# A change to a kernel

A Trainium2 kernel in raw Bass. Each change is traced through the code before it is run; then its result is given, and at the end why.

## The inputs

From the reference program:

~~~python
kernel_name = 'mk_vit_tower_d2_tok_img768_r4_bd6747'
~~~

The reference program's inputs, by name, type and shape:

~~~text
x: float32 [16, 3, 96, 96]
L0_tok_ln_gamma: float32 [3840]
L0_tok_ln_beta: float32 [3840]
L0_tok_W: float32 [192, 3840]
L0_tok_b: float32 [192]
L0_attn_Wqkv: float32 [576, 192]
L0_attn_Wproj: float32 [192, 192]
L0_attn_bproj: float32 [192]
L0_attn_s_q: float32 []
L0_attn_s_k: float32 []
L0_attn_s_v: float32 []
L0_attn_s_attn: float32 []
L0_attn_s_after: float32 []
L0_ffn_router_w: float32 [192, 8]
L0_ffn_router_b: float32 [8]
L0_ffn_w1: float32 [8, 192, 512]
L0_ffn_w2: float32 [8, 192, 512]
L0_ffn_w3: float32 [8, 512, 192]
L1_attn_ln1_w: float32 [192]
L1_attn_ln1_b: float32 [192]
L1_attn_ln2_w: float32 [192]
L1_attn_ln2_b: float32 [192]
L1_attn_in_proj_w: float32 [902, 192]
L1_attn_conv_w: float32 [512, 4]
L1_attn_conv_b: float32 [512]
L1_attn_dt_bias: float32 [6]
L1_attn_A_log: float32 [6]
L1_attn_D_skip: float32 [6]
L1_attn_ssm_norm_w: float32 [384]
L1_attn_out_proj_w: float32 [192, 384]
L1_attn_fc1_w: float32 [768, 192]
L1_attn_fc2_w: float32 [192, 384]
L1_ffn_router_w: float32 [8, 192]
L1_ffn_Wg: float32 [8, 768, 192]
L1_ffn_Wu: float32 [8, 768, 192]
L1_ffn_Wd: float32 [8, 192, 768]
~~~

## The kernel

This version passes the check below. Parts that the changes do not touch are left out, as marked.

~~~python
from contextlib import ExitStack
import numpy as np
import concourse.bass as bass
from concourse import mybir
ALU = mybir.AluOpType
ACT = mybir.ActivationFunctionType
F32 = mybir.dt.float32
BF16 = mybir.dt.bfloat16
I32 = mybir.dt.int32
U32 = mybir.dt.uint32
AX = mybir.AxisListType
P = 128
IMGS, CH, SIDE, PATCH = 16, 3, 96, 16
GRID = SIDE // PATCH
NTOK = GRID * GRID
T = IMGS * NTOK
TT = (T + P - 1) // P
TPAD = TT * P
LAST = T - (TT - 1) * P
D, DH, DM = 192, 96, 2
HB = IMGS // 2 * NTOK
WIN = GRID + 1
NWIN = IMGS * WIN * WIN
NCH = CH * 2 * 4
NALL = NCH + CH * 2
RING = 12
KTOK = PATCH * PATCH * CH * 5
PAIRS = IMGS // 2
HEADS, HD = 12, 16
HH = HEADS // 2
QLO, QHI, AHI = -4.0, 3.0, 7.0
MAGIC = 12582912.0
EPS = 1e-5
E = 8
SSH, SSD, SSN = 6, 64, 64
DI = SSH * SSD
DC = 4
HP = DI // P
SEG = NTOK + DC - 1
M1_TILES = (T + E * (P - 1)) // P
M2_TILES = (2 * T + E * (P - 1)) // P
M1_H, M2_H = 512, 768
WARM_START, WARM_SCORES, WARM_SORTED, WARM_NORM = 20, 6, 9, 12
TILE_BANK = (4, 5, 6, 7, 1)
SUMS = 8
N_CONST = 28
W2 = 2 * HH * NTOK
SEGW = SSH * NTOK
def token_sums(eng, first, src, row, tot, step):
    w = src.rearrange("p y (r x) -> p (y r) x", x=WIN)
    step(eng.tensor_tensor(row.rearrange("p y r x -> p (y r) x"), w[:, :, 0:GRID], w[:, :, 1:WIN], ALU.add))
    r = row.rearrange("p y (b r) x -> p y b (r x)", r=WIN)
    t = tot[:, 0:T].rearrange("p (b n) -> p b n", n=NTOK)
    step(eng.tensor_tensor(t, r[:, 0, :, 0:NTOK], r[:, 0, :, GRID:GRID + NTOK], ALU.add))
    step(eng.tensor_tensor(t, t, r[:, 1, :, 0:NTOK], ALU.add))
    step(eng.tensor_tensor(t, t, r[:, 1, :, GRID:GRID + NTOK], ALU.add))
    for wy in range(2):
        for xh in range(2):
            half = slice(64 * xh, 64 * xh + 64)
            c = src[half, 1 - wy].rearrange("p (b r x) -> p b r x", r=WIN, x=WIN)
            c = c[:, :, wy:wy + GRID, 1 - xh:1 - xh + GRID]
            th = tot[half, 0:T].rearrange("p (b r x) -> p b r x", r=GRID, x=GRID)
            step(eng.tensor_tensor(th, th, c, ALU.add))
def build(nc, A, out):
    with ExitStack() as ctx:
        def sb(name, shape, dt=F32, scope=ctx):
            return scope.enter_context(nc.sbuf_tensor(name, shape, dt))
        ps = ctx.enter_context(nc.psum_tensor("ps", [P, 8, 512], F32))
        def row_of(b, n, parts=P):
            return ps[0:parts, b:b + n, :].rearrange("p b n -> p (b n)")
        def two_halves(b, parts=P):
            return ps[0:parts, b:b + 2, 0:HB]
        def scratch(name, n, dt):
            return nc.dram_tensor(name, (n * P, D), dt, kind="Internal").ap()
        sorted_x = [scratch("sorted_x0", M1_TILES, F32), scratch("sorted_x1", M2_TILES, F32)]
        sorted_y = [scratch("sorted_y0", M1_TILES, BF16), scratch("sorted_y1", M2_TILES, F32)]
        ident = sb("ident", [P, P])
        identb = sb("identb", [P, P], BF16)
        ones = sb("ones", [P, P])
        onesb = sb("onesb", [P, P], BF16)
        earlier = sb("earlier", [P, P], BF16)
# ... lines 82 to 87 left out
        inv_k = sb("inv_k", [P, 1])
        eps_t = sb("eps_t", [P, 1])
        magic_t = sb("magic_t", [P, 1])
        neg_magic = sb("neg_magic", [P, 1])
        zeros = sb("zeros", [P, D])
        ones8 = sb("ones8", [P, E])
        busy = sb("busy", [P, 512], BF16)
        wqkv = sb("wqkv", [DH, DM, 3 * D])
# ... lines 96 to 113 left out
        arena = ExitStack()
# ... lines 115 to 117 left out
        w3 = [sb(f"w3_{i}", [P, M2_H // P, D]) for i in range(2)]
        h = sb("h", [P, TT, D])
        hb = sb("hb", [P, TT, D])
        xn = sb("xn", [P, TT, D])
        xt = sb("xt", [DH, DM, TPAD])
        xtp = sb("xtp", [DH, DM, IMGS, 64])
        st6 = sb("st6", [P, TT, 6])
# ... lines 125 to 142 left out
        pick = sb("pick", [P, 2, TT, E])
        slotf = sb("slotf", [P, 2, TT])
        slot = sb("slot", [P, 2, TT], I32)
        teb = sb("teb", [1, M2_TILES, E])
        tef = sb("tef", [1, M2_TILES])
        te = sb("te", [1, M2_TILES], I32)
        gsum = sb("gsum", [P, TT])
        gate = sb("gate", [P, 2, TT])
        arena = ExitStack()
# ... lines 152 to 160 left out
        tot = sb("tot", [P, 2, TPAD], scope=arena)
# ... lines 162 to 169 left out
        arena = ExitStack()
# ... lines 171 to 178 left out
        pre = sb("pre", [P, 2, W2], scope=arena)
# ... lines 180 to 184 left out
        rsc = sb("rsc", [P, 5], scope=arena)
        c_sc = sb("c_sc", [P, 4], scope=arena)
        arena.close()
        arena = ExitStack()
        xg = sb("xg", [P, M2_TILES, D], scope=arena)
        xgt = sb("xgt", [DH, DM, M2_TILES * P], scope=arena)
        sg = sb("sg", [P, 2, M2_H // 2], scope=arena)
        ht = sb("ht", [P, 2, M2_H // 2], scope=arena)
        ysb = [sb("ysb0", [P, 2, D], BF16, scope=arena), sb("ysb1", [P, 2, D], scope=arena)]
        yg = [sb("yg0", [P, 1, TT, D], BF16, scope=arena), sb("yg1", [P, 2, TT, D], scope=arena)]
        arena.close()
        arena = ExitStack()
# ... lines 197 to 217 left out
        S = {n: ctx.enter_context(nc.semaphore(n)) for n in """
            d_gam d_x0 d_x1 d_x2 d_w0 d_w1 d_w2 d_wu d_att d_ssm d_zero1 d_zero2 d_out
            d_scat1 d_scat2 d_xg0 d_xg1 d_xg2 d_xg3 d_w12a d_w12b d_w3a d_w3b d_ya d_yb d_yg
            g_const g_pad g_sq a_beta g_wout g_hb g_ssm
            v_c v_rs v_top a_cv a_dtr a_ssr v_wug v_weff v_st v_acc v_h v_bn v_mv v_xn v_xt v_qe v_ki v_vi v_pre v_clip v_oi v_ot
            v_var v_v2 v_lg v_oh v_slot v_te v_gt v_ht v_cv v_u v_one v_la g_av v_gm v_mix v_dtx v_ys v_yz
            v_x2 v_fc v_cs
            a_sq a_xp a_s12 a_std a_xt a_qf a_vf a_at a_of a_ot a_ex a_gt a_sg a_y a_cp a_z a_xs a_dt
            a_dec a_ysq a_fc
# ... lines 227 to 230 left out
        d_y = (S["d_ya"], S["d_yb"])
        MOE = (dict(n=M1_TILES, hid=M1_H, k=1, w12=A["m1_w12"], w3=A["m1_w3"], before=0),
               dict(n=M2_TILES, hid=M2_H, k=2, w12=A["m2_w12"], w3=A["m2_w3"], before=M1_TILES))
        N_ATT, N_SSM, N_FIRST = 16 * 7, 16 * 13, 10
        block = ctx.enter_context(nc.Block())
        @block.sync
        def _(sp):
            def load(dst, src, s):
                sp.dma_start(dst, src).then_inc(S[s], 16)
            load(gam[:], A["gam"], "d_gam")
            load(bet[:], A["bet"], "d_gam")
            load(wall[:, NCH:NALL, :], A["w_un"], "d_wu")
            for c in range(CH):
                load(wall[:, 8 * c:8 * c + 8, :], A["w_sh"][:, 8 * c:8 * c + 8, :], f"d_w{c}")
                load(xw[:, c], A["xw"][:, c], f"d_x{c}")
            for dst, name in ((wqkv, "wqkv"), (wproj, "wproj"), (bproj, "bproj"), (scales, "scales"),
                              (tok_b, "tok_b"), (rw[0], "rw1"), (rb1, "rb1")):
                load(dst[:], A[name], "d_att")
            for dst, name in ((rw[1], "rw2"), (inproj, "inproj"), (convw, "convw"), (convb, "convb"),
                              (dskip, "dskip"), (dtb, "dtb"), (alog, "alog"), (normw, "normw"),
                              (outproj, "outproj"), (fc1, "fc1"), (fc2, "fc2"), (ln1, "ln1"), (ln2, "ln2")):
                load(dst[:], A[name], "d_ssm")
            sp.wait_ge(S["g_const"], 1)
            for m in range(2):
                load(sorted_x[m].rearrange("(n p) d -> p n d", p=P),
                     zeros[:].unsqueeze(1).broadcast_to([P, MOE[m]["n"], D]), f"d_zero{m + 1}")
            def experts_io(m):
                r = MOE[m]
                n, hid, before = r["n"], r["hid"], r["before"]
                def expert(j):
                    return sp.value_load(te[0:1, bass.ds(j, 1)], min_val=0, max_val=E - 1)
                def up_weights(e, b):
                    sp.dma_start(w12[b][:, :, 0:2 * hid],
                                 r["w12"][bass.ds(e, 1)].rearrange("e p m n -> (e p) m n")).then_inc(d_w12[b], 16)
                def down_weights(e, b):
                    sp.dma_start(w3[b][:, 0:hid // P, :],
                                 r["w3"][bass.ds(e, 1)].rearrange("e p c n -> (e p) c n")).then_inc(d_w3[b], 16)
                sp.wait_ge(S["v_te"], m + 1)
                for b in range(2):
                    e = expert(b)
                    up_weights(e, b)
                    down_weights(e, b)
                sp.wait_ge(S[f"d_scat{m + 1}"], 16 * TT * r["k"])
                q = n // 4
                for i in range(4):
                    load(xg[:, q * i:q * i + q, :],
                         sorted_x[m].rearrange("(n p) d -> p n d", p=P)[:, q * i:q * i + q, :], f"d_xg{i}")
                with sp.Fori(1, n // 2) as i:
                    for b in range(2):
                        e = expert(i * 2 + b)
                        sp.wait_ge(S["p_gu"], i * 4 + (2 * b - 2 + 2 * before))
                        up_weights(e, b)
                        sp.wait_ge(S["p_y"], i * 2 + (b - 1 + before))
                        down_weights(e, b)
            experts_io(0)
            experts_io(1)
            for t in range(TT):
                rows = P if t < TT - 1 else LAST
                sp.wait_ge(S["v_h"], 4 * TT + 2 * t + 2)
                load(out[t * P:t * P + rows, :], h[0:rows, t, :], "d_out")
            sp.wait_ge(S["d_out"], 16 * TT)
        @block.gpsimd
        def _(pool):
            g = nc.gpsimd
            made = [0]
            def const(ins):
                made[0] += 1
                ins.then_inc(S["g_const"], 1)
                pool.wait_ge(S["g_const"], made[0])
            const(g.memset(zeros[:], 0.0))
            const(g.memset(ones[:], 1.0))
            const(g.memset(inv_k[:], 1.0 / KTOK))
            const(g.memset(eps_t[:], EPS))
# ... lines 304 to 310 left out
            assert made[0] == N_FIRST
            g.memset(xt[:, :, T:TPAD], 0.0).then_inc(S["g_pad"], 1)
            g.memset(xtp[:, :, :, NTOK:64], 0.0).then_inc(S["g_pad"], 1)
            n_sq = [0]
            def step(ins):
                n_sq[0] += 1
                ins.then_inc(S["g_sq"], 1)
                pool.wait_ge(S["g_sq"], n_sq[0])
            pool.wait_ge(S["a_sq"], 2)
            step(g.tensor_tensor(xsq[:, 0], xsq[:, 0], xsq[:, 1], ALU.add))
            pool.wait_ge(S["a_sq"], 3)
            step(g.tensor_tensor(xsq[:, 0], xsq[:, 0], xsq[:, 2], ALU.add))
            token_sums(g, 0, xsq[:, 0], row[:, 1], tot[:, 1], step)
# ... lines 324 to 347 left out
                         allow_small_or_imprecise_dtypes=True))
            const(g.iota(iota_t[:], pattern=[[1, M2_TILES], [0, E]], base=0, channel_multiplier=0,
                         allow_small_or_imprecise_dtypes=True))
            assert made[0] == N_CONST
            pool.wait_ge(S["v_h"], TT)
            g.memset(ki[:, :, :, NTOK:64], 0.0).then_inc(S["g_pad"], 1)
            g.memset(vi[:], 0.0).then_inc(S["g_pad"], 1)
            g.memset(at[:, :, W2:512], 0.0).then_inc(S["g_pad"], 1)
            g.memset(ot[:, :, T:TPAD], 0.0).then_inc(S["g_pad"], 1)
            pool.wait_ge(S["d_att"], N_ATT)
            g.tensor_tensor(hb[:], h[:], bproj[:].unsqueeze(1).broadcast_to([P, TT, D]), ALU.add)\
                .then_inc(S["g_hb"], 1)
            pool.wait_ge(S["d_ssm"], N_SSM)
            g.tensor_tensor(outproj[:], outproj[:], normw[:].unsqueeze(2).broadcast_to([P, HP, D]), ALU.mult)\
                .then_inc(S["g_wout"], 1)
            def experts_io(m):
                r = MOE[m]
                n, before = r["n"], r["before"]
                pool.wait_ge(S["v_slot"], m + 1)
                pool.wait_ge(S["v_xn"], TT * (2 if m == 0 else 6))
                pool.wait_ge(S[f"d_zero{m + 1}"], 16)
                for k in range(r["k"]):
                    for t in range(TT):
                        rows = P if t < TT - 1 else LAST
                        g.indirect_dma_start(
                            sorted_x[m], bass.IndirectOffsetOnAxis(ap=slot[0:rows, k, t:t + 1], axis=0),
                            xn[0:rows, t, :], None).then_inc(S[f"d_scat{m + 1}"], 16)
                with pool.Fori(0, n // 2) as i:
                    for b in range(2):
                        pool.wait_ge(S["a_y"], i * 2 + (b + 1 + before))
                        dst = sorted_y[m].rearrange("(n p) d -> n p d", p=P)[bass.ds(i * 2 + b, 1)]
                        g.dma_start(dst.rearrange("n p d -> (n p) d"), ysb[m][:, b, :]).then_inc(d_y[b], 16)
                for b in range(2):
                    pool.wait_ge(d_y[b], 8 * (n + before))
                for t in range(TT):
                    for k in range(r["k"]):
                        rows = P if t < TT - 1 else LAST
                        g.indirect_dma_start(
                            yg[m][0:rows, k, t, :], None, sorted_y[m],
                            bass.IndirectOffsetOnAxis(ap=slot[0:rows, k, t:t + 1], axis=0))\
                            .then_inc(S["d_yg"], 16)
            experts_io(0)
            pool.wait_ge(S["v_h"], 3 * TT)
            g.memset(xpad[:, :, :, 0:DC - 1], 0.0).then_inc(S["g_ssm"], 1)
            g.memset(xst[:, :, :, NTOK:64], 0.0).then_inc(S["g_ssm"], 1)
            g.memset(bt[:, :, NTOK:64], 0.0).then_inc(S["g_ssm"], 1)
            g.memset(yt[:, :, T:TPAD], 0.0).then_inc(S["g_ssm"], 1)
            g.memset(dtr[:, :, NTOK:64], 0.0).then_inc(S["g_ssm"], 1)
            g.memset(ssr[:, T:TPAD], 0.0).then_inc(S["g_ssm"], 1)
            pool.wait_ge(S["v_la"], 1)
            g.tensor_tensor(av[:].rearrange("p j h n -> p (j h) n"),
                            dtw[:, 1].rearrange("p j h -> p (j h)").unsqueeze(2)
                            .broadcast_to([P, PAIRS * SSH, NTOK]),
                            upto[:].unsqueeze(1).broadcast_to([P, PAIRS * SSH, NTOK]), ALU.mult)\
                .then_inc(S["g_av"], 1)
            pool.wait_ge(S["v_x2"], TT)
            g.tensor_tensor(hb[:], h[:], x2[:], ALU.add).then_inc(S["g_hb"], 1)
            experts_io(1)
        @block.scalar
        def _(act):
# ... lines 408 to 434 left out
            def deviations(i):
                for t in range(TT):
                    act.wait_ge(S["v_mv"], TT * (i - 1) + t + 1)
                    a.activation(std[:, t:t + 1], mv[:, t, 1:2], ACT.Sqrt, bias=eps_t[:])\
                        .then_inc(S["a_std"], 1)
            def transposed(i, padded=False, ln=None):
                act.wait_ge(S["p_tr"], 2 * i - 1)
                act.wait_ge(S["g_pad"], 2)
                src = row_of(0, 2, DH)[:, 0:T]
                dst = xt[:, 0, 0:T]
                if padded:
                    src = src.rearrange("p (b n) -> p b n", n=NTOK)
                    dst = xtp[:, 0, :, 0:NTOK]
                if ln is None:
                    a.copy(dst, src).then_inc(S["a_xt"], 1)
                else:
                    act.wait_ge(S["d_ssm"], N_SSM)
                    a.activation(dst, src, ACT.Identity, bias=ln[:, 1, 0:1],
                                 scale=ln[:, 0, 0:1]).then_inc(S["a_xt"], 1)
# ... lines 454 to 456 left out
            for r in range(4):
# ... lines 458 to 462 left out
                a.activation(qf[:, r, :].rearrange("p (b n) -> p b n", b=2), two_halves(4 + 2 * (r % 2), DH),
                             ACT.Identity,
                             bias=magic_t[0:DH, :], scale=rsc[0:DH, r // 2:r // 2 + 1]).then_inc(S["a_qf"], 1)
            act.wait_ge(S["g_pad"], 6)
            for j in range(PAIRS):
# ... lines 468 to 472 left out
            for q in range(4):
                act.wait_ge(S["p_av"], 2 * q + 2)
                a.activation(of[:, 2 * q:2 * q + 2, :].rearrange("p j d -> p (j d)"), ps[:, q, 0:2 * D],
                             ACT.Identity, bias=magic_t[:], scale=c_sc[:, 1:2]).then_inc(S["a_of"], 1)
            act.wait_ge(S["p_otr"], 1)
            a.copy(ot[:, 0, 0:T].rearrange("p (b n) -> p b n", n=NTOK),
                   ps[0:DH, 4, :].bitcast(BF16).rearrange("p (b n) -> p b n", n=64)[:, :, 0:NTOK])\
                .then_inc(S["a_ot"], 1)
            def experts(m):
                r = MOE[m]
                n, half, before = r["n"], r["hid"] // 2, r["before"]
                deviations(2 if m == 0 else 5)
                transposed(2 if m == 0 else 5)
                act.wait_ge(S["v_lg"], m + 1)
                s = slice(0, E) if m == 0 else slice(0, 1)
                a.activation(ex8[:, :, s], below[:, :, s], ACT.Exp).then_inc(S["a_ex"], 1)
                q = n // 4
# ... lines 490 to 493 left out
                def silu(j, s):
                    act.wait_ge(S["p_gu"], j * 2 + (s + 1 + 2 * before))
                    a.activation(sg[:, s, 0:half], ps[:, 2 * s, 0:half], ACT.Silu).then_inc(S["a_sg"], 1)
                def result(j, b, stored=None):
                    act.wait_ge(S["p_y"], j + (1 + before))
                    if stored is not None:
                        act.wait_ge(d_y[b], stored * 16 + 8 * before)
                    a.copy(ysb[m][:, b, :], ps[:, 4 + b, 0:D]).then_inc(S["a_y"], 1)
                silu(0, 0)
                silu(0, 1)
# ... lines 504 to 574 left out
        def _(dve):
            v = nc.vector
            chain = [0]
            def link(ins):
                chain[0] += 1
                ins.then_inc(S["v_c"], 1)
                dve.wait_ge(S["v_c"], chain[0])
# ... lines 582 to 598 left out
            def step(ins):
                n_st[0] += 1
                ins.then_inc(S["v_st"], 1)
                dve.wait_ge(S["v_st"], n_st[0])
# ... lines 603 to 626 left out
            v.tensor_scalar(var[:], var[:], 0.0, None, ALU.max).then_inc(S["v_var"], 1)
# ... lines 628 to 630 left out
            def embedded(t):
                dve.wait_ge(S["p_ht"], t + 1)
                link(v.scalar_tensor_tensor(out=h[:, t, :], in0=s12[:, 0, :], scalar=negmu[:, t:t + 1],
                                            in1=ps[:, TILE_BANK[t], 0:D], op0=ALU.mult, op1=ALU.add))
                v.scalar_tensor_tensor(out=h[:, t, :], in0=h[:, t, :], scalar=prstd[:, t:t + 1],
                                       in1=s12[:, 1, :], op0=ALU.mult, op1=ALU.add).then_inc(S["v_h"], 1)
            def statistics(i, t, src, between=None):
                v.bn_stats(st6[:, t, :], src[:, t, :]).then_inc(S["v_bn"], 1)
                if between is not None:
                    between()
                dve.wait_ge(S["v_bn"], TT * (i - 1) + t + 1)
                v.bn_aggr(mv[:, t, :], st6[:, t, :]).then_inc(S["v_mv"], 1)
            def layer_norm(i, tile, src, ready, base, stds):
                n_r = TT * (i - 1 if i < 3 else i - 2)
                def reciprocal(t):
                    dve.wait_ge(S["a_std"], stds + t + 1)
                    v.reciprocal(rstd[:, t:t + 1], std[:, t:t + 1]).then_inc(S["v_rs"], 1)
                def normalised(t):
                    dve.wait_ge(S["v_rs"], n_r + t + 1)
                    v.tensor_scalar(xn[:, t, :], src[:, t, :], mv[:, t, 0:1], rstd[:, t:t + 1],
                                    ALU.subtract, ALU.mult).then_inc(S["v_xn"], 1)
# ... lines 652 to 659 left out
            def transposed(i, padded=False, ln=None):
                dve.wait_ge(S["p_tr"], 2 * i)
                dve.wait_ge(S["g_pad"], 2)
                src = row_of(2, 2, DH)[:, 0:T]
                dst = xt[:, 1, 0:T]
                if padded:
                    src = src.rearrange("p (b n) -> p b n", n=NTOK)
                    dst = xtp[:, 1, :, 0:NTOK]
                if ln is None:
                    v.tensor_copy(dst, src).then_inc(S["v_xt"], 1)
                else:
                    dve.wait_ge(S["d_ssm"], N_SSM)
                    v.tensor_scalar(dst, src, ln[:, 0, 1:2], ln[:, 1, 1:2], ALU.mult, ALU.add)\
                        .then_inc(S["v_xt"], 1)
# ... lines 674 to 692 left out
            for i in range(2):
                r = slice(64 * i, 64 * i + 64)
                v.tensor_scalar(vi[r, i], vc[r], QHI, None, ALU.min).then_inc(S["v_vi"], 1)
            dve.wait_ge(S["g_pad"], 6)
            for m in range(DM):
                dve.wait_ge(S["a_qf"], m + 3)
                link(v.tensor_scalar(kc[:, m, :], qf[:, 2 + m, :], MAGIC, QLO, ALU.subtract, ALU.max))
                v.tensor_scalar(ki[:, m, :, 0:NTOK], kc[:, m, :].rearrange("p (b n) -> p b n", n=NTOK),
                                QHI, None, ALU.min).then_inc(S["v_ki"], 1)
            dve.wait_ge(S["v_cs"], 3)
            for j in range(PAIRS):
                dve.wait_ge(S["p_sc"], j + 1)
                if j >= 2:
                    dve.wait_ge(S["a_at"], j - 1)
                v.tensor_scalar(pre[:, j % 2, :], ps[:, 4 + j % 4, 0:W2], c_sc[:, 0:1], rsc[:, 3:4],
                                ALU.mult, ALU.mult).then_inc(S["v_pre"], 1)
                dve.wait_ge(S["v_pre"], j + 1)
                v.tensor_scalar(pre[:, j % 2, :], pre[:, j % 2, :], AHI, MAGIC, ALU.min, ALU.add)\
                    .then_inc(S["v_clip"], 1)
            for q in range(4):
                dve.wait_ge(S["a_of"], q + 1)
                j2 = slice(2 * q, 2 * q + 2)
                link(v.tensor_scalar(oc[:, j2], of[:, j2], MAGIC, QLO, ALU.subtract, ALU.max))
                v.tensor_scalar(oi[:, j2], oc[:, j2], QHI, None, ALU.min).then_inc(S["v_oi"], 1)
            dve.wait_ge(S["p_otr"], 2)
            v.tensor_copy(ot[:, 1, 0:T].rearrange("p (b n) -> p b n", n=NTOK),
# ... lines 719 to 721 left out
            def attended(t):
                dve.wait_ge(S["p_proj"], t + 1)
                v.scalar_tensor_tensor(out=h[:, t, :], in0=ps[:, TILE_BANK[t], 0:D], scalar=scales[:, 4:5],
                                       in1=hb[:, t, :], op0=ALU.mult, op1=ALU.add).then_inc(S["v_h"], 1)
            def experts(m, tile):
                r = MOE[m]
                n, half, before, K = r["n"], r["hid"] // 2, r["before"], r["k"]
                i_ln = 2 if m == 0 else 5
                layer_norm(i_ln, tile, h, "v_h", TT * (1 if m == 0 else 3),
                           TT + 1 if m == 0 else 3 * TT + 4)
# ... lines 732 to 749 left out
                    v.tensor_copy(ohb[:], oh[:, 0]).then_inc(S["v_oh"], 1)
# ... lines 751 to 753 left out
                    v.tensor_tensor(ohb[:], oh[:, 0], oh[:, 1], ALU.add).then_inc(S["v_oh"], 1)
# ... lines 755 to 763 left out
                link(v.tensor_reduce(tef[:, 0:n], teb[:, 0:n, :], AX.X, ALU.add))
                v.tensor_scalar(te[:, 0:n], tef[:, 0:n], float(E - 1), None, ALU.min).then_inc(S["v_te"], 1)
                link(v.tensor_tensor(base_e[:], cum_e[:], tiles_e[:], ALU.subtract))
                link(v.tensor_scalar(base_e[:], base_e[:], float(P), None, ALU.mult))
                link(v.tensor_tensor(rank_b[:], ps[:, 7, 0:TT * E].rearrange("p (t e) -> p t e", e=E),
                                     base_e[:].unsqueeze(1).broadcast_to([P, TT, E]), ALU.add))
                for k in range(K):
                    link(v.tensor_tensor(pick[:, k], rank_b[:], oh[:, k], ALU.mult))
                    link(v.tensor_reduce(slotf[:, k], pick[:, k], AX.X, ALU.add))
                v.tensor_copy(slot[:, 0:K], slotf[:, 0:K]).then_inc(S["v_slot"], 1)
                dve.wait_ge(S["a_ex"], m + 1)
                if K == 1:
# ... lines 776 to 782 left out
                for i in range(4):
                    dve.wait_ge(S["p_gt"], 8 * m + 2 * i + 2)
                    v.tensor_copy(xgt[:, 1, q * i * P:q * (i + 1) * P], ps[0:DH, 5 + 2 * (i % 2), 0:q * P])\
                        .then_inc(S["v_gt"], 1)
                def product(j, s):
                    dve.wait_ge(S["a_sg"], j * 2 + (s + 1 + 2 * before))
                    v.tensor_tensor(ht[:, s, 0:half], sg[:, s, 0:half], ps[:, 2 * s + 1, 0:half], ALU.mult)\
                        .then_inc(S["v_ht"], 1)
                with dve.Fori(0, n // 2) as i:
                    for b in range(2):
                        for s in range(2):
                            product(i * 2 + b, s)
                for t in range(TT):
                    rows = P if t < TT - 1 else LAST
                    dve.wait_ge(S["d_yg"], 16 * (TT * (1 if m else 0) + TT * K))
                    for k in range(K):
                        v.scalar_tensor_tensor(out=h[0:rows, t, :], in0=yg[m][0:rows, k, t, :],
                                               scalar=gate[0:rows, k, t:t + 1], in1=h[0:rows, t, :],
                                               op0=ALU.mult, op1=ALU.add).then_inc(S["v_h"], 1)
                        if K == 2 and k == 0:
                            dve.wait_ge(S["v_h"], 4 * TT + 2 * t + 1)
                    if m == 0:
                        dve.wait_ge(S["v_h"], 2 * TT + t + 1)
                        statistics(3, t, h)
            experts(0, attended)
            dve.wait_ge(S["a_std"], 2 * TT + 2)
            link(v.reciprocal(rstd[:], std[:]))
            link(v.tensor_tensor(var2[:], mv[:, :, 1], rstd[:], ALU.mult))
            v.tensor_tensor(var2[:], var2[:], rstd[:], ALU.mult).then_inc(S["v_v2"], 1)
            dve.wait_ge(S["a_std"], 2 * TT + 3)
            link(v.reciprocal(rstd2[:], std2[:]))
            link(v.tensor_tensor(rstd2[:], rstd2[:], rstd[:], ALU.mult))
            for dst, r in ((xn2, rstd2), (xn, rstd)):
                for t in range(TT):
                    v.tensor_scalar(dst[:, t, :], h[:, t, :], mv[:, t, 0:1], r[:, t:t + 1],
                                    ALU.subtract, ALU.mult).then_inc(S["v_xn"], 1)
            transposed(3, padded=True, ln=ln1)
            v.tensor_scalar(nega[:, 2], alog[:], 88.7, None, ALU.min).then_inc(S["v_u"], 1)
# ... lines 821 to 828 left out
            v.tensor_scalar(dtw[:, 3], dtw[:, 2], 1.0, None, ALU.add).then_inc(S["v_one"], 1)
# ... lines 830 to 846 left out
            v.tensor_scalar(dtw[:, 1], dtw[:, 1], 200.0, -1.0, ALU.min, ALU.mult).then_inc(S["v_la"], 1)
# ... lines 848 to 883 left out
                v.tensor_tensor(yt[:, r, 0:T], yt[:, r, 0:T], zs[:, r, :], ALU.mult).then_inc(S["v_yz"], 1)
            dve.wait_ge(S["a_std"], 2 * TT + 4)
            link(v.reciprocal(rstd2[:], std2[:]))
            def scanned(t):
                dve.wait_ge(S["p_out"], t + 1)
                v.scalar_tensor_tensor(out=x2[:, t, :], in0=ps[:, TILE_BANK[t], 0:D],
                                       scalar=rstd2[:, t:t + 1], in1=xn[:, t, :], op0=ALU.mult, op1=ALU.add)\
                    .then_inc(S["v_x2"], 1)
# ... lines 892 to 899 left out
            def fed_forward(t):
                dve.wait_ge(S["p_f2"], t + 1)
                v.tensor_tensor(h[:, t, :], ps[:, TILE_BANK[t], 0:D], hb[:, t, :], ALU.add)\
                    .then_inc(S["v_h"], 1)
            experts(1, fed_forward)
        @block.tensor
        def _(pe):
            mm = nc.tensor.matmul
            def keep_busy(bank, n):
                for _ in range(n):
                    mm(ps[:, bank, :], busy[:, 0:P], busy[:], start=True, stop=True)
            pe.wait_ge(S["g_const"], N_FIRST)
            keep_busy(0, WARM_START)
            def chunk(n, t):
                return mm(ps[:, TILE_BANK[t], 0:D], xp[:, n % RING, t * P:t * P + P], weff[:, n, :],
                          start=(n == 0), stop=(n == NCH - 1))
# ... lines 916 to 919 left out
                for t in range(TT):
                    ins = chunk(n, t)
                ins.then_inc(S["p_ch"], 1)
            pe.wait_ge(S["v_st"], SUMS + 2)
            pe.wait_ge(S["g_sq"], SUMS + 2)
            for t in range(TT):
                for s in range(2):
                    ins = mm(ps[:, 2, 2 * t + s:2 * t + s + 1], tot[:, s, t * P:t * P + P], inv_k[:],
                             start=True, stop=True)
            ins.then_inc(S["p_st"], 1)
            pe.wait_ge(S["v_weff"], 3 * CH)
            pe.wait_ge(S["a_xp"], NCH)
            for t in range(TT):
                for n in range(NCH - 8, NCH):
                    ins = chunk(n, t)
                ins.then_inc(S["p_ht"], 1)
                if t == 1:
                    for s in range(2):
                        pe.wait_ge(S["v_acc"], 1 if s == 0 else 5)
                        mm(ps[:, 3, s * D:s * D + D], ones[:], acc[:, s, :], start=True, stop=True)\
                            .then_inc(S["p_st"], 1)
            def transposes(i, src, count):
                for t in range(TT):
                    pe.wait_ge(S["v_xn"], count + t + 1)
                    for m in range(DM):
                        ins = nc.tensor.transpose(row_of(2 * m, 2, DH)[:, t * P:t * P + P],
                                                  src[:, t, m * DH:m * DH + DH], ident[:])
                        if t == TT - 1:
                            ins.then_inc(S["p_tr"], 1)
                    keep_busy(TILE_BANK[t % 4], 2)
                pe.wait_ge(S["a_xt"], i)
                pe.wait_ge(S["v_xt"], i)
            def windows(m, b):
                return xtp[:, m, 8 * b:8 * b + 8, 0:NTOK]
            transposes(1, xn, 0)
            pe.wait_ge(S["d_att"], N_ATT)
            for r in range(4):
                if r == 2:
# ... lines 958 to 970 left out
            def scores(j):
                if j == 0:
                    pe.wait_ge(S["a_vf"], 1)
                    keep_busy(0, WARM_SCORES)
                    pe.wait_ge(S["v_qe"], 2 * HH)
                    pe.wait_ge(S["v_ki"], 2)
                    pe.wait_ge(S["a_qf"], 4)
                if j >= 4:
                    pe.wait_ge(S["v_pre"], j - 3)
                for i in range(2):
                    for m in range(DM):
                        ins = mm(ps[64 * i:64 * i + 64, 4 + j % 4, m * HH * NTOK:(m + 1) * HH * NTOK],
                                 ki[:, m, 2 * j + i, :],
                                 qe[:, m, 2 * j + i].rearrange("p h n -> p (h n)"), start=True, stop=True)
                ins.then_inc(S["p_sc"], 1)
            def attend(j):
                if j == 0:
                    pe.wait_ge(S["v_vi"], 2)
                pe.wait_ge(S["a_at"], j + 1)
                for i in range(2):
                    for hh in range(HEADS):
                        ins = mm(ps[64 * i:64 * i + 64, j // 2, (j % 2) * D + hh * HD:(j % 2) * D + (hh + 1) * HD],
                                 at[:, j % 2, hh * NTOK:hh * NTOK + 64], vi[:, i, j, hh * HD:(hh + 1) * HD],
                                 start=True, stop=True)
                ins.then_inc(S["p_av"], 1)
            for j in range(PAIRS + 4):
                if j >= 4:
                    attend(j - 4)
                if j < PAIRS:
                    scores(j)
            for m in range(DM):
# ... lines 1002 to 1048 left out
                def up(j, b, s, wait=True):
                    if s == 0:
                        pe.wait_ge(d_w12[b], (j + (2 - b)) * 8 + 8 * before)
                    if wait:
                        pe.wait_ge(S["v_ht"], j * 2 + (s - 1 + 2 * before))
                    for g in range(2):
                        for c in range(tiles):
                            col = g * hid + (s * tiles + c) * P
                            for m in range(DM):
                                ins = mm(ps[:, 2 * s + g, c * P:c * P + P], w12[b][:, m, col:col + P],
                                         xgt[:, m, bass.ds(j * P, P)], start=(m == 0), stop=(m == 1))
                    ins.then_inc(S["p_gu"], 1)
                def down(j, b, s, wait=True):
                    pe.wait_ge(S["v_ht"], j * 2 + (s + 1 + 2 * before))
                    if s == 0:
                        pe.wait_ge(d_w3[b], (j + (2 - b)) * 8 + 8 * before)
                    if s == 0 and wait:
                        pe.wait_ge(S["a_y"], j + (before - 1))
                    for c in range(tiles):
                        ins = mm(ps[:, 4 + b, 0:D], ht[:, s, c * P:c * P + P], w3[b][:, s * tiles + c, :],
                                 start=(s == 0 and c == 0), stop=(s == 1 and c == tiles - 1))
                    if s == 1:
                        ins.then_inc(S["p_y"], 1)
# ... lines 1072 to 1133 left out
            def token_major(j):
                if j == 1:
                    pe.wait_ge(S["v_gm"], 1)
                if j >= 2:
                    pe.wait_ge(S["v_dtx"], j - 1)
                for r in range(HP):
                    ins = nc.tensor.transpose(ps[:, 6 + j % 2, r * P:r * P + P],
                                              xst[:, r, 2 * j:2 * j + 2, :].rearrange("p i n -> p (i n)"),
                                              ident[:])
                ins.then_inc(S["p_xs"], 1)
# ... lines 1144 to 1200 left out
def _halves(w):
    return w.reshape(DM, DH, -1).transpose(1, 0, 2)
def _chunks(w):
    return w.reshape(-1, P, w.shape[-1]).transpose(1, 0, 2)
def _patch_rows(w):
    n = w.shape[0]
    w = w.reshape(n, 2, 8, 2, 8, 5, CH)
    sh = np.stack([w[..., s, :] for s in (1, 3, 4, 2)])
    sh = sh.transpose(4, 3, 5, 6, 2, 0, 1)
    sh = sh.reshape(P, NCH, n)
    un = w[..., 0, :]
    un = un[:, ::-1, :, ::-1]
    un = un.transpose(3, 2, 4, 5, 1, 0).reshape(P, CH * 2, n)
    return sh, un
def _rows(w):
    return np.broadcast_to(w.reshape(1, -1), (P, w.size))
def kernel(**inputs):
# ... lines 1218 to 1241 left out
    L = "L1_attn_"
# ... lines 1243 to 1256 left out
    for name, arr in a.items():
        arrays["in_" + name] = np.ascontiguousarray(arr)
        aps[name] = nc.dram_tensor("in_" + name, arr.shape, mybir.dt.from_np(arr.dtype),
                                   kind="ExternalInput").ap()
    out = nc.dram_tensor("out_h", (T, D), F32, kind="ExternalOutput").ap()
# ... lines 1262 to 1265 left out
~~~

## The check

Each version is built for the chip and then run in the instruction-level simulator with its race detector on. The run must end, and the outputs must be finite and agree with the reference within bounds. A version can fail by a data race, a semaphore race, a deadlock, NaN or inf, wrong values, a read of memory that it has not written, or a refusal by the build. The simulator fills memory that was never written with NaN and refuses most reads of bytes that still belong to an earlier tile.

## Change 1, to the kernel above

~~~diff
--- before.py
+++ after.py
@@ -40,10 +40,10 @@
 M1_TILES = (T + E * (P - 1)) // P
 M2_TILES = (2 * T + E * (P - 1)) // P
 M1_H, M2_H = 512, 768
-WARM_START, WARM_SCORES, WARM_SORTED, WARM_NORM = 20, 6, 9, 12
+WARM_START, WARM_SCORES, WARM_SORTED, WARM_NORM = 20, 12, 9, 12
 TILE_BANK = (4, 5, 6, 7, 1)
 SUMS = 8
-N_CONST = 28
+N_CONST = 31
 W2 = 2 * HH * NTOK
 SEGW = SSH * NTOK
 def token_sums(eng, first, src, row, tot, step):
@@ -70,10 +70,12 @@
             return ps[0:parts, b:b + n, :].rearrange("p b n -> p (b n)")
         def two_halves(b, parts=P):
             return ps[0:parts, b:b + 2, 0:HB]
-        def scratch(name, n, dt):
-            return nc.dram_tensor(name, (n * P, D), dt, kind="Internal").ap()
-        sorted_x = [scratch("sorted_x0", M1_TILES, F32), scratch("sorted_x1", M2_TILES, F32)]
-        sorted_y = [scratch("sorted_y0", M1_TILES, BF16), scratch("sorted_y1", M2_TILES, F32)]
+        def scratch(name, rows, cols, dt):
+            return nc.dram_tensor(name, (rows, cols), dt, kind="Internal").ap()
+        sorted_x = [scratch("sorted_x0", M1_TILES * P, D + 1, F32),
+                    scratch("sorted_x1", M2_TILES * P, D + 1, F32)]
+        token_y = [scratch("token_y0", TPAD + P, D, BF16),
+                   scratch("token_y1", 2 * TPAD + P, D, F32)]
         ident = sb("ident", [P, P])
         identb = sb("identb", [P, P], BF16)
         ones = sb("ones", [P, P])
@@ -89,7 +91,7 @@
         eps_t = sb("eps_t", [P, 1])
         magic_t = sb("magic_t", [P, 1])
         neg_magic = sb("neg_magic", [P, 1])
-        zeros = sb("zeros", [P, D])
+        blank = sb("blank", [P, 2, D + 1])
         ones8 = sb("ones8", [P, E])
         busy = sb("busy", [P, 512], BF16)
         wqkv = sb("wqkv", [DH, DM, 3 * D])
@@ -118,7 +120,8 @@
         w3 = [sb(f"w3_{i}", [P, M2_H // P, D]) for i in range(2)]
         h = sb("h", [P, TT, D])
         hb = sb("hb", [P, TT, D])
-        xn = sb("xn", [P, TT, D])
+        xn_row = sb("xn_row", [P, TT, D + 1])
+        xn = xn_row[:, :, 0:D]
         xt = sb("xt", [DH, DM, TPAD])
         xtp = sb("xtp", [DH, DM, IMGS, 64])
         st6 = sb("st6", [P, TT, 6])
@@ -186,7 +189,10 @@
         c_sc = sb("c_sc", [P, 4], scope=arena)
         arena.close()
         arena = ExitStack()
-        xg = sb("xg", [P, M2_TILES, D], scope=arena)
+        xn_row2 = sb("xn_row2", [P, TT, D + 1], scope=arena)
+        waited = sb("waited", [P, 2], I32, scope=arena)
+        idt = sb("idt", [P, 2], I32, scope=arena)
+        xg = sb("xg", [P, M2_TILES, D + 1], scope=arena)
         xgt = sb("xgt", [DH, DM, M2_TILES * P], scope=arena)
         sg = sb("sg", [P, 2, M2_H // 2], scope=arena)
         ht = sb("ht", [P, 2, M2_H // 2], scope=arena)
@@ -220,7 +226,7 @@
             d_scat1 d_scat2 d_xg0 d_xg1 d_xg2 d_xg3 d_w12a d_w12b d_w3a d_w3b d_ya d_yb d_yg
             g_const g_pad g_sq a_beta g_wout g_hb g_ssm
             v_c v_rs v_top a_cv a_dtr a_ssr v_wug v_weff v_st v_acc v_h v_bn v_mv v_xn v_xt v_qe v_ki v_vi v_pre v_clip v_oi v_ot
-            v_var v_v2 v_lg v_oh v_slot v_te v_gt v_ht v_cv v_u v_one v_la g_av v_gm v_mix v_dtx v_ys v_yz
+            v_var v_v2 v_lg v_oh v_slot v_te v_gt v_ht v_cv v_u v_one a_xn2 g_id g_idt v_la g_av v_gm v_mix v_dtx v_ys v_yz
             v_x2 v_fc v_cs
             a_sq a_xp a_s12 a_std a_xt a_qf a_vf a_at a_of a_ot a_ex a_gt a_sg a_y a_cp a_z a_xs a_dt
             a_dec a_ysq a_fc
@@ -231,7 +237,7 @@
         d_y = (S["d_ya"], S["d_yb"])
         MOE = (dict(n=M1_TILES, hid=M1_H, k=1, w12=A["m1_w12"], w3=A["m1_w3"], before=0),
                dict(n=M2_TILES, hid=M2_H, k=2, w12=A["m2_w12"], w3=A["m2_w3"], before=M1_TILES))
-        N_ATT, N_SSM, N_FIRST = 16 * 7, 16 * 13, 10
+        N_ATT, N_SSM, N_FIRST = 16 * 7, 16 * 13, 13
         block = ctx.enter_context(nc.Block())
         @block.sync
         def _(sp):
@@ -250,10 +256,10 @@
                               (dskip, "dskip"), (dtb, "dtb"), (alog, "alog"), (normw, "normw"),
                               (outproj, "outproj"), (fc1, "fc1"), (fc2, "fc2"), (ln1, "ln1"), (ln2, "ln2")):
                 load(dst[:], A[name], "d_ssm")
-            sp.wait_ge(S["g_const"], 1)
+            sp.wait_ge(S["g_const"], 3)
             for m in range(2):
                 load(sorted_x[m].rearrange("(n p) d -> p n d", p=P),
-                     zeros[:].unsqueeze(1).broadcast_to([P, MOE[m]["n"], D]), f"d_zero{m + 1}")
+                     blank[:, m:m + 1, :].broadcast_to([P, MOE[m]["n"], D + 1]), f"d_zero{m + 1}")
             def experts_io(m):
                 r = MOE[m]
                 n, hid, before = r["n"], r["hid"], r["before"]
@@ -282,6 +288,12 @@
                         up_weights(e, b)
                         sp.wait_ge(S["p_y"], i * 2 + (b - 1 + before))
                         down_weights(e, b)
+                for b in range(2):
+                    sp.wait_ge(d_y[b], 8 * (n + before))
+                for k in range(r["k"]):
+                    y = token_y[m][k * TPAD:(k + 1) * TPAD, :].rearrange("(t p) d -> p t d", p=P)
+                    load(yg[m][:, k, 0:TT - 1, :], y[:, 0:TT - 1], "d_yg")
+                    load(yg[m][0:LAST, k, TT - 1, :], y[0:LAST, TT - 1], "d_yg")
             experts_io(0)
             experts_io(1)
             for t in range(TT):
@@ -297,7 +309,12 @@
                 made[0] += 1
                 ins.then_inc(S["g_const"], 1)
                 pool.wait_ge(S["g_const"], made[0])
-            const(g.memset(zeros[:], 0.0))
+            const(g.memset(blank[:], 0.0))
+            for m in range(2):
+                const(g.iota(blank[:, m, D:D + 1].bitcast(I32), pattern=[[0, 1]], base=(m + 1) * TPAD,
+                             channel_multiplier=1))
+            const(g.iota(xn_row[:, :, D:D + 1].bitcast(I32), pattern=[[P, TT], [0, 1]], base=0,
+                         channel_multiplier=1))
             const(g.memset(ones[:], 1.0))
             const(g.memset(inv_k[:], 1.0 / KTOK))
             const(g.memset(eps_t[:], EPS))
@@ -363,29 +380,34 @@
             def experts_io(m):
                 r = MOE[m]
                 n, before = r["n"], r["before"]
+                if m == 1:
+                    pool.wait_ge(S["v_h"], 4 * TT)
+                    g.iota(xn_row2[:, :, D:D + 1].bitcast(I32), pattern=[[P, TT], [0, 1]], base=TPAD,
+                           channel_multiplier=1).then_inc(S["g_id"], 1)
                 pool.wait_ge(S["v_slot"], m + 1)
                 pool.wait_ge(S["v_xn"], TT * (2 if m == 0 else 6))
                 pool.wait_ge(S[f"d_zero{m + 1}"], 16)
-                for k in range(r["k"]):
+                for k, rows_of in enumerate((xn_row, xn_row2)[0:r["k"]]):
+                    if k == 1:
+                        pool.wait_ge(S["a_xn2"], 1)
+                        pool.wait_ge(S["g_id"], 1)
                     for t in range(TT):
                         rows = P if t < TT - 1 else LAST
                         g.indirect_dma_start(
                             sorted_x[m], bass.IndirectOffsetOnAxis(ap=slot[0:rows, k, t:t + 1], axis=0),
-                            xn[0:rows, t, :], None).then_inc(S[f"d_scat{m + 1}"], 16)
+                            rows_of[0:rows, t, :], None).then_inc(S[f"d_scat{m + 1}"], 16)
+                pool.wait_ge(S["d_xg3"], 16 * (m + 1))
                 with pool.Fori(0, n // 2) as i:
                     for b in range(2):
-                        pool.wait_ge(S["a_y"], i * 2 + (b + 1 + before))
-                        dst = sorted_y[m].rearrange("(n p) d -> n p d", p=P)[bass.ds(i * 2 + b, 1)]
-                        g.dma_start(dst.rearrange("n p d -> (n p) d"), ysb[m][:, b, :]).then_inc(d_y[b], 16)
-                for b in range(2):
-                    pool.wait_ge(d_y[b], 8 * (n + before))
-                for t in range(TT):
-                    for k in range(r["k"]):
-                        rows = P if t < TT - 1 else LAST
+                        j = i * 2 + b
+                        pool.wait_ge(S["a_y"], j + (1 + before))
+                        g.tensor_copy(idt[:, b:b + 1], xg[:, bass.ds(j, 1), D].bitcast(I32))\
+                            .then_inc(S["g_idt"], 1)
+                        pool.wait_ge(S["g_idt"], j + (1 + before))
+                        g.tensor_copy(waited[:, b:b + 1], idt[:, b:b + 1])
                         g.indirect_dma_start(
-                            yg[m][0:rows, k, t, :], None, sorted_y[m],
-                            bass.IndirectOffsetOnAxis(ap=slot[0:rows, k, t:t + 1], axis=0))\
-                            .then_inc(S["d_yg"], 16)
+                            token_y[m], bass.IndirectOffsetOnAxis(ap=idt[:, b:b + 1], axis=0),
+                            ysb[m][:, b, :], None).then_inc(d_y[b], 16)
             experts_io(0)
             pool.wait_ge(S["v_h"], 3 * TT)
             g.memset(xpad[:, :, :, 0:DC - 1], 0.0).then_inc(S["g_ssm"], 1)
@@ -483,6 +505,9 @@
                 n, half, before = r["n"], r["hid"] // 2, r["before"]
                 deviations(2 if m == 0 else 5)
                 transposed(2 if m == 0 else 5)
+                if m == 1:
+                    act.wait_ge(S["v_xn"], 6 * TT)
+                    a.copy(xn_row2[:, :, 0:D], xn[:]).then_inc(S["a_xn2"], 1)
                 act.wait_ge(S["v_lg"], m + 1)
                 s = slice(0, E) if m == 0 else slice(0, 1)
                 a.activation(ex8[:, :, s], below[:, :, s], ACT.Exp).then_inc(S["a_ex"], 1)
@@ -704,7 +729,7 @@
                 dve.wait_ge(S["p_sc"], j + 1)
                 if j >= 2:
                     dve.wait_ge(S["a_at"], j - 1)
-                v.tensor_scalar(pre[:, j % 2, :], ps[:, 4 + j % 4, 0:W2], c_sc[:, 0:1], rsc[:, 3:4],
+                v.tensor_scalar(pre[:, j % 2, :], ps[:, 4 + j % 3, 0:W2], c_sc[:, 0:1], rsc[:, 3:4],
                                 ALU.mult, ALU.mult).then_inc(S["v_pre"], 1)
                 dve.wait_ge(S["v_pre"], j + 1)
                 v.tensor_scalar(pre[:, j % 2, :], pre[:, j % 2, :], AHI, MAGIC, ALU.min, ALU.add)\
@@ -794,7 +819,7 @@
                             product(i * 2 + b, s)
                 for t in range(TT):
                     rows = P if t < TT - 1 else LAST
-                    dve.wait_ge(S["d_yg"], 16 * (TT * (1 if m else 0) + TT * K))
+                    dve.wait_ge(S["d_yg"], 16 * (2 if m == 0 else 6))
                     for k in range(K):
                         v.scalar_tensor_tensor(out=h[0:rows, t, :], in0=yg[m][0:rows, k, t, :],
                                                scalar=gate[0:rows, k, t:t + 1], in1=h[0:rows, t, :],
@@ -920,13 +945,6 @@
                 for t in range(TT):
                     ins = chunk(n, t)
                 ins.then_inc(S["p_ch"], 1)
-            pe.wait_ge(S["v_st"], SUMS + 2)
-            pe.wait_ge(S["g_sq"], SUMS + 2)
-            for t in range(TT):
-                for s in range(2):
-                    ins = mm(ps[:, 2, 2 * t + s:2 * t + s + 1], tot[:, s, t * P:t * P + P], inv_k[:],
-                             start=True, stop=True)
-            ins.then_inc(S["p_st"], 1)
             pe.wait_ge(S["v_weff"], 3 * CH)
             pe.wait_ge(S["a_xp"], NCH)
             for t in range(TT):
@@ -934,6 +952,13 @@
                     ins = chunk(n, t)
                 ins.then_inc(S["p_ht"], 1)
                 if t == 1:
+                    pe.wait_ge(S["v_st"], SUMS + 2)
+                    pe.wait_ge(S["g_sq"], SUMS + 2)
+                    for u in range(TT):
+                        for s in range(2):
+                            ins = mm(ps[:, 2, 2 * u + s:2 * u + s + 1], tot[:, s, u * P:u * P + P], inv_k[:],
+                                     start=True, stop=True)
+                    ins.then_inc(S["p_st"], 1)
                     for s in range(2):
                         pe.wait_ge(S["v_acc"], 1 if s == 0 else 5)
                         mm(ps[:, 3, s * D:s * D + D], ones[:], acc[:, s, :], start=True, stop=True)\
@@ -975,11 +1000,11 @@
                     pe.wait_ge(S["v_qe"], 2 * HH)
                     pe.wait_ge(S["v_ki"], 2)
                     pe.wait_ge(S["a_qf"], 4)
-                if j >= 4:
-                    pe.wait_ge(S["v_pre"], j - 3)
+                if j >= 3:
+                    pe.wait_ge(S["v_pre"], j - 2)
                 for i in range(2):
                     for m in range(DM):
-                        ins = mm(ps[64 * i:64 * i + 64, 4 + j % 4, m * HH * NTOK:(m + 1) * HH * NTOK],
+                        ins = mm(ps[64 * i:64 * i + 64, 4 + j % 3, m * HH * NTOK:(m + 1) * HH * NTOK],
                                  ki[:, m, 2 * j + i, :],
                                  qe[:, m, 2 * j + i].rearrange("p h n -> p (h n)"), start=True, stop=True)
                 ins.then_inc(S["p_sc"], 1)
@@ -993,9 +1018,10 @@
                                  at[:, j % 2, hh * NTOK:hh * NTOK + 64], vi[:, i, j, hh * HD:(hh + 1) * HD],
                                  start=True, stop=True)
                 ins.then_inc(S["p_av"], 1)
-            for j in range(PAIRS + 4):
-                if j >= 4:
-                    attend(j - 4)
+            for j in range(PAIRS + 3):
+                if j >= 3:
+                    keep_busy(7, 5 if j == 3 else 1)
+                    attend(j - 3)
                 if j < PAIRS:
                     scores(j)
             for m in range(DM):
~~~

### Trace

**Step 1. Hunks in order.**
- Constants: WARM_SCORES 6→12, N_CONST 28→31, N_FIRST 10→13.
- DRAM: `sorted_x` rows gain a column D; `sorted_y` becomes `token_y`, TPAD+P or 2·TPAD+P rows.
- SBUF: `zeros` becomes `blank`, `xn` a view of `xn_row`; new `xn_row2`, `waited`, `idt`; `xg` is D+1 wide.
- Semaphores: `a_xn2`, `g_id`, `g_idt` added.
- Sync: waits for three constants, fills from `blank`, loads `yg` after `d_y`.
- Pool: three more constants; scatters tagged rows; copies ids and scatters results; the gather and its `d_y` waits leave.
- Act: copies `xn` to `xn_row2`.
- DVE: score bank `4 + j % 3`; `d_yg` thresholds 2 and 6 times 16.
- PE: token-sum matmuls move under `t == 1`; scores use three banks; `keep_busy(7, ..)`; attend lag 3.

**Step 2. Constant counts.** One memset of `zeros` goes; one memset and three iotas come: 10−1+4=13, and 28+3=31. The asserts agree. The first three are `blank` and its two iotas, which is what `sp.wait_ge(S["g_const"], 3)` covers. Each `const` waits for itself, so the iota over `blank` column D follows the memset. Waits in the left-out Act lines are not visible.

**Step 3. Ids and shapes.** T=576, TT=5, TPAD=640, LAST=64; tiles are 1592//128=12 and 2168//128=16. `xn_row` holds t·128+p. `xn_row2` holds 640+t·128+p. Padding holds 640+p for m=0 and 1280+p for m=1. The largest are 767 of 768 rows and 1407 of 1408. All are in bounds, and far below 2^24, so an fp32 path in `g.tensor_copy` would keep them exact. Both operands of that copy are SBUF int32 views of one element per partition; the dynamic part is `bass.ds(j, 1)`. DMA moves the id bits through fp32 tensors without a cast.

**Step 4. Are all `yg` rows written?** Each token is scattered to its slot with its own id, so its result returns to row id. Sync reads rows 0..575 for k=0 and 640..1215 for k=1, stopping at `0:LAST` in the last tile. Padding ids are outside those ranges. Two loads for m=0 give 32; four more give 96. These equal DVE's `16 * (2 if m == 0 else 6)`. Sync first waits `8 * (n + before)`: 96 is six DMAs per parity, and 224 is fourteen. The count is exact.

**Step 5. Does Pool read `xg` before it lands?** `a_y` at 1+before follows PE's use of the gathered tiles, and Pool also waits `d_xg3`. Could quarter 0 be late while quarter 3 has landed? The left-out PE transposes carry the quarter waits. DVE prints its four `xgt` copies, each after `p_gt`, before `product`; `p_y`, and hence `a_y`, follows `product`. The data dependency therefore passes every quarter.

**Step 6. `idt` reuse.** For j=0 the copy increments `g_idt` to 1 and Pool waits for 1; for j=5 it waits 6; for the last m=0 tile, 12. m=1 starts at 13. At j=2 `idt[:, 0:1]` is overwritten, perhaps while DMA 0 reads it? Pool first needs `a_y` 3, and `result(j, b, stored)` waits `d_y[b]` before refilling the same `ysb`. The exact stored arguments lie among left-out lines, but this is the wait that protects `ysb` itself. Between experts, `d_y` goes to Sync, `d_yg`, DVE's `v_h`, and Pool's `4 * TT` wait. For `waited`, each core touches its own partitions in sequence, nothing reads the result, and the next `g_idt` completion follows the earlier copy on that core.

**Step 7. Do two result scatters write one place?** Real rows differ. Padding rows do not: tiles j and j+1 can both have padding at p=127 and both write row 767. Pool issues j+1 after `a_y` j+2, which demands only DMA j−1. The Trainium skill's DMA page says that DMAs on one queue are not ordered in completion, so these dump writes are physically unordered. Within one DMA the 128 dump ids are distinct. Does the value matter? No printed line reads rows from 640 for m=0 or 1280 for m=1; Sync's slices stop at k·TPAD+TPAD. Values cannot be harmed. Whether the detector resolves runtime row indices is not printed: the earlier unordered scatters into `sorted_x` had disjoint rows, so they do not settle it. This stays an open risk.

**Step 8. `xn_row2`.** Act writes columns 0..191 after `v_xn` 30; Pool writes column 192 after `v_h` 20. The bytes are disjoint. Pool waits `a_xn2` and `g_id` before the k=1 scatter. Aliased scan and feed-forward buffers are consumed by then, because `v_h` 20 follows `p_f2` for all tiles. `v_xn` counts 5, 10, 20 after the double loop, 25, 30, consistent with Pool's `TT * 6`. Act's `v_xn` wait follows transposed(5), whose PE inputs already needed those rows, so it creates no cycle.

**Step 9. `waited` and aliases.** At the end of m=0 its last copy has no increment. Later owners of these bytes follow `v_h`, via the DMA that Pool issues after that copy. DMA page facts give SWDGE descriptors to Pool cores after that point in the queue; a completion edge for the copy is not explicit. The arena's left-out lines hide which tensor lies there, so no fault is shown.

**Step 10. Three score banks.** Scores 0,1,2 use 4,5,6; score 3 uses 4 after `v_pre` 1; score 7 uses 5 after `v_pre` 5, the read of score 4. DVE uses the same index. At j=3 attend(0) needs `a_at` 1, available from score 0, then score 3 is issued; at j=10 attend(7). DVE at j=2 needs `a_at` 1, so no cycle appears. Bank 7 held `qf` projections; scores(0) waits `a_qf` 4, so dummy writes follow those reads. Attend uses banks 0..3, and no score reader uses 7.

**Step 11. Moved statistics.** The `v_st` and `g_sq` waits now come after tiles 0 and 1 complete. Bank 2 is not among (4,5,6,7,1). `p_st` still rises first for token sums, then twice for bank 3. A cycle would require DVE or Act to await `p_st` before `v_weff` or `a_xp`; those lines are partly left out, and the printed `embedded` waits `p_ht` afterwards, compatible with the move.

**Step 12. Weighing.** No certain wrong value or hang follows. The riskiest access is the overlapping dump write of step 7: no line orders it, but the `y` slices keep it out of every read. A detector report there is the main alternative. The forecast is a pass, with a data race next.

Verdict before the run: it passes the check (chance of passing: 64 in 100).

### Result

The version failed with a data race.

~~~text
RaceCondition: Single-core race (core 0)
WRITE(token_y0) without proper synchronization with prior op WRITE(token_y0) that updates d_ya to 16, but this WRITE only waited on d_ya >= 0. Both are SDMA packets (numbered per (queue, engine) ring, over the whole run, in the order their producers registered them): prior is packet #5 on SWDGE queue 0 (qPoolDynamic) engine 6; current is packet #6 on SWDGE queue 0 (qPoolDynamic) engine 6: same ring (engine 6), but no packet from #5 up to (not including) #6 carries DMB or WB, and a bit on the later packet itself orders nothing before it. Remedy: DMB or WB on the earlier packet (or one between t [cut]
Prior Instruction I-470 :  PL DMACopy out=[dt.bfloat16@token_y0_set:[[192, 768], [1, 192]]] in=[dt.bfloat16@ysb0_set:[[384, 128], [1, 192]], dt.int32@idt_set:[[2, 128], [1, 1]], R[Pool_last_index_468]] queue=qPoolDynamic mode=Copy oob_is_err=True cce_op=AluOpType.bypass single_packet=False ant_dge_precooked=False  update:S[d_ya]+=16
Current Instruction I-487 :  PL DMACopy out=[dt.bfloat16@token_y0_set:[[192, 768], [1, 192]]] in=[dt.bfloat16@ysb0_set+192:[[384, 128], [1, 192]], dt.int32@idt_set+1:[[2, 128], [1, 1]], R[Pool_last_index_485]] queue=qPoolDynamic mode=Copy oob_is_err=True cce_op=AluOpType.bypass single_packet=False ant_dge_precooked=False  update:S[d_yb]+=16
~~~

## Trying a fix

Step 7 found it: I-470 (`d_ya`) is tile 0's scatter and I-487 (`d_yb`) tile 1's, overlapping in dump rows from 640 of `token_y0`. Adjacent tiles need separate dump rows; `ysb` reuse likely orders equal parities. The message is cut in its remedy.

~~~diff
--- before.py
+++ after.py
@@ -75,6 +75,6 @@
         sorted_x = [scratch("sorted_x0", M1_TILES * P, D + 1, F32),
                     scratch("sorted_x1", M2_TILES * P, D + 1, F32)]
-        token_y = [scratch("token_y0", TPAD + P, D, BF16),
-                   scratch("token_y1", 2 * TPAD + P, D, F32)]
+        token_y = [scratch("token_y0", 2 * TPAD + 2 * P, D, BF16),
+                   scratch("token_y1", 2 * TPAD + 2 * P, D, F32)]
         ident = sb("ident", [P, P])
         identb = sb("identb", [P, P], BF16)
@@ -259,6 +259,7 @@
             sp.wait_ge(S["g_const"], 3)
             for m in range(2):
-                load(sorted_x[m].rearrange("(n p) d -> p n d", p=P),
-                     blank[:, m:m + 1, :].broadcast_to([P, MOE[m]["n"], D + 1]), f"d_zero{m + 1}")
+                for b in range(2):
+                    load(sorted_x[m].rearrange("(n b p) d -> p b n d", b=2, p=P)[:, b],
+                         blank[:, b:b + 1, :].broadcast_to([P, MOE[m]["n"] // 2, D + 1]), f"d_zero{m + 1}")
             def experts_io(m):
                 r = MOE[m]
@@ -311,6 +312,6 @@
                 pool.wait_ge(S["g_const"], made[0])
             const(g.memset(blank[:], 0.0))
-            for m in range(2):
-                const(g.iota(blank[:, m, D:D + 1].bitcast(I32), pattern=[[0, 1]], base=(m + 1) * TPAD,
+            for b in range(2):
+                const(g.iota(blank[:, b, D:D + 1].bitcast(I32), pattern=[[0, 1]], base=2 * TPAD + b * P,
                              channel_multiplier=1))
             const(g.iota(xn_row[:, :, D:D + 1].bitcast(I32), pattern=[[P, TT], [0, 1]], base=0,
@@ -387,5 +388,5 @@
                 pool.wait_ge(S["v_slot"], m + 1)
                 pool.wait_ge(S["v_xn"], TT * (2 if m == 0 else 6))
-                pool.wait_ge(S[f"d_zero{m + 1}"], 16)
+                pool.wait_ge(S[f"d_zero{m + 1}"], 32)
                 for k, rows_of in enumerate((xn_row, xn_row2)[0:r["k"]]):
                     if k == 1:
~~~

Even tiles dump to rows 1280..1407 and odd tiles to 1408..1535, of 1536 rows, so neighbouring scatters share no row. The constants stay at 13 and 31, and SBUF use is unchanged. Each `d_zero` semaphore now collects two fills, awaited at 32. The remaining risks are the left-out `stored` arguments that should order tiles j and j+2, and a fault in `waited` or an alias that the early stop hid. A pass is the more likely end. Chance of passing: 72 in 100.

The patched version passed the check.

The pass confirms that separate dump rows for even and odd tiles cure the fault; it was not run on a chip. Equal-parity tiles still share rows, ordered by the `d_y[b]` wait in `result`, whose `stored` arguments the try guessed at from left-out lines. No result scatter waits more than before; the scatters into `sorted_x` now wait for both fills, at 32. The patch costs a larger `token_y` and a second fill per `sorted_x`.

## Why change 1 failed

The rule that decides is in the message and in the Trainium skill's DMA page: on one ring, with no packet between that carries DMB or WB, a later write is not ordered after an earlier write, so two writes to one row need a wait, or on Pool's queue a wait or an explicit drain, between them. Before the change no such wait was needed. The store `[bass.ds(i * 2 + b, 1)]` gave each tile its own 128 rows of `sorted_y`, padding included.

On a chip the writes really are unordered, but the `y` slices end at `(k + 1) * TPAD`, so no printed line reads a dump row. Only the checker objects; that is not run on a chip.

The trace in hindsight. Step 7 found the exact rows and the missing wait, then let harmlessness of the value settle the forecast: "Values cannot be harmed." The check fails unordered overlapping writes, whether read or not.

Its doubt, "Whether the detector resolves runtime row indices is not printed", could be narrowed. The passing kernel issues `sorted_x` scatters with no wait between them, to disjoint rows. A detector that ignored rows would very likely have refused those; one that resolves rows sees the shared dump rows. If it also takes the writes of one queue as unordered, either of these fails this version; a detector that left runtime-indexed writes out altogether would pass both, and no printed line before the run excludes that. The patched version, whose neighbouring scatters remain unordered but share no row, passed, which fits a detector that resolves rows.

The overlap is also no rare event. The 576 tokens can fill at most 4 of 12 tiles, so at least 8 hold padding, and of six even-odd pairs at least two are padded in both tiles. With padding at each tile's tail they share p=127. Step 12 therefore ranked a likely report, over an overlap that is certain, as only the alternative. The counts in steps 2, 4 and 10 recount correctly.

To carry over. When scatters of several tiles send padding to shared dump rows, check that a semaphore orders them or that tiles whose scatters can be in flight together have separate rows. The check reports unordered overlapping DMA writes even where nothing reads the rows.
